# A change to a kernel

A Trainium2 kernel in Tile for eight cores. Each change is traced through the code before it is run; then its result is given, and at the end why.

## The inputs

From the reference program:

~~~python
kernel_name = 'mk_adaln_d1_jaxref_r8_e971c3'
~~~

The reference program's inputs, by name, type and shape, before any split over the cores:

~~~text
L0_attn_x: bfloat16 [1, 2048, 256]
L0_attn_w_qa: bfloat16 [256, 96]
L0_attn_q_a_norm_w: bfloat16 [96]
L0_attn_w_qb: bfloat16 [96, 3072]
L0_attn_w_kva: bfloat16 [256, 128]
L0_attn_kv_a_norm_w: bfloat16 [64]
L0_attn_w_kvb: bfloat16 [64, 4096]
L0_attn_w_o: bfloat16 [2048, 256]
L0_ffn_w_gate: bfloat16 [256, 8]
L0_ffn_wi_0: bfloat16 [8, 256, 128]
L0_ffn_wi_1: bfloat16 [8, 256, 128]
L0_ffn_wo: bfloat16 [8, 128, 256]
L0_c: bfloat16 [1, 256]
L0_wmod: bfloat16 [256, 1536]
~~~

## The kernel

This version passes the check below.

~~~python
from itertools import islice
import numpy as np
import ml_dtypes
import concourse.bass as bass
from concourse import mybir
BF = mybir.dt.bfloat16
F32 = mybir.dt.float32
ALU = mybir.AluOpType
ACTF = mybir.ActivationFunctionType
GROUPS = [list(range(8))]
S, D, H, NB = 2048, 256, 16, 16
QL, KL, DN, DR = 96, 64, 128, 64
SCALE = 1.0 / np.sqrt(192.0)
def input_shard_spec():
    ax = ("core_a", "core_b", "hbm")
    return {
        "L0_attn_w_qb": (None, ax),
        "L0_attn_w_kvb": (None, ax),
        "L0_attn_w_o": (ax, None),
    }
def _tables():
    inv = (1.0 / (10000.0 ** (np.arange(0, DR, 2, dtype=np.float32) / DR))).astype(np.float32)
    fr = np.outer(np.arange(S, dtype=np.float32), inv)
    emb = np.concatenate((fr, fr), -1)
    cos, sin = np.cos(emb), np.sin(emb)
    tok = np.concatenate((cos, sin), -1).reshape(2, 8, 8, 16, 128)
    tok = tok.transpose(2, 1, 3, 0, 4).reshape(8, 128, 2, 128)
    tra = np.stack((cos.T, sin.T), 1).reshape(DR, 2, 4, 512).transpose(2, 0, 1, 3)
    tra = np.concatenate((tra, tra), 1)
    con = np.zeros((128, 11, 128), np.float32)
    con[:, 0] = np.eye(128)
    con[:, 1] = np.triu(np.ones((128, 128)))
    con[:, 2] = -1e30 * np.tril(np.ones((128, 128)), -1)
    for e in range(8):
        con[e, 3 + e, :] = 1.0
    b = ml_dtypes.bfloat16
    return tok.astype(b), tra.astype(b), con.astype(b)
def kernel(tc, ins, outs):
    nc = tc.nc
    out = outs[0][0]
    x = ins["L0_attn_x"][0]
    tok_np, tra_np, con_np = _tables()
    tok_d = nc.inline_tensor(tok_np, name="tok_tab")
    tra_d = nc.inline_tensor(tra_np, name="tra_tab")
    con_d = nc.inline_tensor(con_np, name="con_tab")
    with tc.sbuf_pool(name="w", bufs=1) as wp, tc.sbuf_pool(name="a", bufs=2) as ap_, \
            tc.psum_pool(name="ps", bufs=1) as pp:
        def wt(shape, dt=BF, name=None):
            return wp.tile(shape, dt, name=name)
        def mm_ps(shape, dt=F32):
            return pp.tile(shape, dt, name="mm", tag="mm", bufs=2)
        pid = nc.sync.partition_id()
        xv = x.rearrange("(b r p) d -> r b p d", r=8, p=16)
        idt = wt([128, 3, 128], name="idt")
        esel = wt([128, 8, 128], name="esel")
        xt = [wt([128, D], name=f"xt{j}") for j in range(2)]
        cs = wt([128, 2, 128], name="cs")
        cT = wt([128, 2], name="cT")
        wmA = wt([128, 2, 512], name="wmA")
        wmB = wt([128, 2, 1024], name="wmB")
        wcat = wt([128, 2, 288], name="wcat")
        wqb = wt([QL, 384], name="wqb")
        wkvb = wt([KL, 512], name="wkvb")
        wo_a = wt([128, 2, 256], name="wo_a")
        wqn_b = wt([QL, 1], name="wqn_b")
        wkn_b = wt([KL, 1], name="wkn_b")
        wqn = wt([QL, 1], F32, name="wqn")
        wkn = wt([128, 1], F32, name="wkn")
        tra = [wt([128, 2, 512], name=f"tra{j}") for j in range(4)]
        wg = wt([128, 2, 8], name="wg")
        wi0 = [wt([128, 8, 128], name=f"wi0{k}") for k in range(2)]
        wi1 = [wt([128, 8, 128], name=f"wi1{k}") for k in range(2)]
        wo = wt([128, 8, 256], name="wo")
        wm = ins["L0_wmod"][:, :].rearrange("(k p) n -> p k n", p=128)
        nc.scalar.dma_start(out=cT[:], in_=ins["L0_c"][0].rearrange("(k p) -> p k", p=128))
        nc.scalar.dma_start(out=wmA[:], in_=wm[:, :, 0:512])
        nc.sync.dma_start(out=xt[0][:], in_=xv[bass.ds(pid, 1), 0:8])
        nc.sync.dma_start(out=idt[:], in_=con_d[:, 0:3, :])
        nc.sync.dma_start(out=wcat[:, :, 96:224], in_=ins["L0_attn_w_kva"][:, :].rearrange("(k p) n -> p k n", p=128))
        nc.sync.dma_start(out=wcat[:, :, 0:96], in_=ins["L0_attn_w_qa"][:, :].rearrange("(k p) n -> p k n", p=128))
        nc.sync.dma_start(out=xt[1][:], in_=xv[bass.ds(pid, 1), 8:16])
        nc.sync.dma_start(out=cs[:], in_=tok_d[bass.ds(pid, 1)].rearrange("o p j d -> (o p) j d"))
        nc.gpsimd.dma_start(out=wqn_b[:], in_=ins["L0_attn_q_a_norm_w"][:].rearrange("(p o) -> p o", o=1))
        nc.gpsimd.dma_start(out=wkn_b[:], in_=ins["L0_attn_kv_a_norm_w"][:].rearrange("(p o) -> p o", o=1))
        nc.sync.dma_start(out=wqb[:], in_=ins["L0_attn_w_qb"][:, :])
        nc.sync.dma_start(out=wkvb[:], in_=ins["L0_attn_w_kvb"][:, :])
        nc.sync.dma_start(out=tra[0][:], in_=tra_d[0])
        nc.sync.dma_start(out=tra[1][:], in_=tra_d[1])
        nc.sync.dma_start(out=wmB[:], in_=wm[:, :, 512:1536])
        nc.sync.dma_start(out=wo_a[:], in_=ins["L0_attn_w_o"][:, :].rearrange("(h p) n -> p h n", p=128))
        def after(dma, dep):
            tc.add_manual_dep(dma.ins, dep.ins.name,
                              mybir.DependencyInfo(mybir.DependencyClass.Sync, mybir.DependencyReason.DATA),
                              reason="bulk load after the gather's operands")
        bulk = [
            (tra[2][:], tra_d[2]),
            (wo[:], ins["L0_ffn_wo"][:, :, :].rearrange("e p n -> p e n")),
            (tra[3][:], tra_d[3]),
            (wg[:], ins["L0_ffn_w_gate"][:, :].rearrange("(k p) n -> p k n", p=128)),
            (wi0[0][:], ins["L0_ffn_wi_0"][:, 0:128, :].rearrange("e p m -> p e m")),
            (wi0[1][:], ins["L0_ffn_wi_0"][:, 128:256, :].rearrange("e p m -> p e m")),
            (wi1[0][:], ins["L0_ffn_wi_1"][:, 0:128, :].rearrange("e p m -> p e m")),
            (wi1[1][:], ins["L0_ffn_wi_1"][:, 128:256, :].rearrange("e p m -> p e m")),
            (esel[:], con_d[:, 3:11, :]),
        ]
        def load_after(dep):
            if bulk:
                dst, src = bulk.pop(0)
                after(nc.sync.dma_start(out=dst, in_=src), dep)
        ident = idt[:, 0]
        tri = idt[:, 1]
        nhalf = wt([128, 2], F32, name="nhalf")
        nc.gpsimd.memset(nhalf[:], -0.5)
        th = wt([128, 2], F32, name="th")
        sc2 = wt([128, 2], F32, name="sc2")
        sc = wt([128, 2], name="sc")
        def silu_c():
            nc.scalar.activation(out=th[:], in_=cT[:], func=ACTF.Tanh, scale=0.5)
            nc.vector.scalar_tensor_tensor(out=sc2[:], in0=th[:], scalar=1.0, in1=cT[:], op0=ALU.add, op1=ALU.mult)
            nc.vector.tensor_scalar(out=sc[:], in0=sc2[:], scalar1=0.5, scalar2=None, op0=ALU.mult)
        mod = wt([128, 8], F32, name="mod")
        def modcols(wm_, col0, dst):
            ps = mm_ps([128, 4])
            for m in range(4):
                for k in range(2):
                    nc.tensor.matmul(ps[:, m:m + 1], wm_[:, k, col0 + 128 * m:col0 + 128 * m + 128], sc[:, k:k + 1],
                                     start=(k == 0), stop=(k == 1))
            nc.vector.tensor_copy(out=mod[:, dst:dst + 2], in_=ps[:, 0:2])
            nc.vector.tensor_scalar(out=mod[:, dst + 2:dst + 4], in0=ps[:, 2:4], scalar1=1.0, scalar2=None, op0=ALU.add)
        def rot_cols(dst, src, n):
            d = dst.rearrange("p k (i two) -> p k i two", two=2)
            s = src.rearrange("p k (i two) -> p k i two", two=2)
            nc.gpsimd.tensor_scalar(out=d[:, :, :, 0], in0=s[:, :, :, 1], scalar1=-1.0, scalar2=0.0, op0=ALU.mult, op1=ALU.add)
            nc.gpsimd.tensor_copy(out=d[:, :, :, 1], in_=s[:, :, :, 0])
        def ln_stats(src, sl, tag, later=False):
            st = ap_.tile([128, 6], F32, name="st" + tag)
            nc.vector.bn_stats(out=st[sl], in_=src[sl])
            mv = ap_.tile([128, 2], F32, name="mv" + tag)
            nc.vector.bn_aggr(out=mv[sl], in_=st[sl])
            rs = ap_.tile([128, 1], F32, name="rs" + tag)
            nc.vector.tensor_scalar(out=rs[sl], in0=mv[sl, 1:2], scalar1=1e-5, scalar2=None, op0=ALU.add)
            if not later:
                ln_pow((mv, rs), sl)
            return mv, rs
        def ln_pow(stats, sl):
            rs = stats[1]
            nc.gpsimd.tensor_tensor(out=rs[sl], in0=rs[sl], in1=nhalf[sl, 0:1], op=ALU.pow)
        def ln_norm(src, stats, sl, tag):
            mv, rs = stats
            xn = ap_.tile([128, 256], BF, name="xn" + tag)
            nc.vector.tensor_scalar(out=xn[sl], in0=src[sl], scalar1=mv[sl, 0:1], scalar2=rs[sl], op0=ALU.subtract, op1=ALU.mult)
            return xn
        def ln_modT(xn, mi, sl, hT, psum, split, diag=None):
            if split:
                pss = [psum([128, 128], F32 if diag is not None else BF) for _ in range(2)]
            else:
                both = psum([128, 2, 128], BF)
                pss = [both[:, 0], both[:, 1]]
            for k, ps in enumerate(pss):
                if diag is not None:
                    nc.tensor.matmul(ps[:, sl], xn[sl, 128 * k:128 * k + 128], diag, start=True, stop=True)
                else:
                    nc.tensor.transpose(ps[:, sl], xn[sl, 128 * k:128 * k + 128], idt[sl, 0, sl])
            for k, ps in enumerate(pss):
                if k and split:
                    nc.scalar.activation(out=hT[k][:, sl], in_=ps[:, sl], func=ACTF.Identity, scale=mod[:, mi + 3:mi + 4],
                                         bias=mod[:, mi + 1:mi + 2])
                else:
                    nc.vector.tensor_scalar(out=hT[k][:, sl], in0=ps[:, sl], scalar1=mod[:, mi + 2 + k:mi + 3 + k],
                                            scalar2=mod[:, mi + k:mi + k + 1], op0=ALU.mult, op1=ALU.add)
        kq = [wt([128, 8, 128], name=f"kq{i}") for i in range(4)]
        va = [wt([128, 8, 72], name=f"va{j}") for j in range(2)]
        wvo_all = wt([128, 8, 256], name="wvo_all")
        ya = [wt([128, n, 256], name=f"ya{n}{k}") for k, n in enumerate((8, 8))]
        o_in = [wt([128, 8, 128], name=f"oin{g}") for g in range(2)]
        mine = [wt([128, 2, 128], name=f"mine{j}") for j in range(2)]
        kt = [wt([128, 128], name=f"kt{j}") for j in range(2)]
        kT = [wt([128, 4, 8, 16], name=f"kT{i}") for i in range(4)]
        wn = wt([96, 128], name="wn")
        wc = wt([96, 2, 64], name="wc")
        wr = wt([96, 2, 64], name="wr")
        def big(shape, dt=F32):
            return pp.tile(shape, dt, name="s", tag="s", bufs=4)
        def warm(n, cols=512):
            ps = pp.tile([128, 512], F32, name="o0")
            for _ in range(n):
                nc.tensor.matmul(ps[:, 0:cols], ident, tra[0][:, 0, 0:cols], start=True, stop=True)
        def p1_a(j):
            return ln_stats(xt[j], slice(0, 128), "p")
        def p1_b(j, stats, mid=None):
            hT = [ap_.tile([128, 128], BF, name=f"hT{k}p") for k in range(2)]
            xn = ln_norm(xt[j], stats, slice(0, 128), "p")
            if mid:
                mid()
            ln_modT(xn, 0, slice(0, 128), hT, mm_ps, True)
            return hT
        def p1_c(j, hT):
            yq, yk = big([128, 96]), big([128, 192])
            for ps, c0, c1 in ((yq, 0, 96), (yk, 96, 288)):
                for k in range(2):
                    nc.tensor.matmul(ps[:], hT[k][:], wcat[:, k, c0:c1], start=(k == 0), stop=(k == 1))
            return yq, yk
        def p1_s(y):
            yq, yk = y
            ss = ap_.tile([128, 2], F32, name="ss")
            rr = ap_.tile([128, 2], F32, name="rr")
            junk = ap_.tile([128, 96], F32, name="junk")
            nc.scalar.activation(out=junk[:], in_=yq[:], func=ACTF.Square, scale=float(96 ** -0.5), accum_out=ss[:, 0:1])
            nc.scalar.activation(out=junk[:, 0:64], in_=yk[:, 0:64], func=ACTF.Square, scale=0.125, accum_out=ss[:, 1:2])
            nc.vector.tensor_scalar(out=rr[:], in0=ss[:], scalar1=1e-6, scalar2=None, op0=ALU.add)
            return rr
        def p1_k(j, y):
            kr = ap_.tile([128, 128], F32, name="kr")
            nc.vector.tensor_tensor(out=kr[:], in0=y[1][:, 64:192], in1=cs[:, j], op=ALU.mult)
            nc.vector.tensor_tensor(out=kt[j][:, 64:128], in0=kr[:, 0:64], in1=kr[:, 64:128], op=ALU.add)
        def p1_r(rr):
            nc.gpsimd.tensor_tensor(out=rr[:], in0=rr[:], in1=nhalf[:, 0:2], op=ALU.pow)
        def p1_d(j, y, rr):
            qn = ap_.tile([128, 96], BF, name="qn")
            nc.vector.tensor_scalar(out=kt[j][:, 0:64], in0=y[1][:, 0:64], scalar1=rr[:, 1:2], scalar2=None, op0=ALU.mult)
            nc.scalar.activation(out=qn[:], in_=y[0][:], func=ACTF.Copy, scale=rr[:, 0:1])
            return qn
        def p1_e(j, qn):
            psk, psq = big([128, 2, 64], BF), big([128, 2, 64], BF)
            nc.tensor.transpose(psk[:].rearrange("p c n -> p (c n)"), kt[j][:], ident)
            nc.tensor.transpose(psq[0:96].rearrange("p c n -> p (c n)"), qn[:], ident)
            nc.vector.tensor_scalar(out=mine[j][:, :, 0:64], in0=psk[:], scalar1=wkn[:], scalar2=None, op0=ALU.mult)
            nc.scalar.activation(out=mine[j][0:96, :, 64:128], in_=psq[0:96], func=ACTF.Copy, scale=wqn[:])
        cc, sems = None, []
        def send(dst, src, **pat):
            sem = sems.pop(0)
            inc = cc.remote_dma_broadcast_einops(dst, src, remote_sem=sem, **pat)
            cc.wait_inc(sem, inc, acquire=[dst])
        def gather_v(j):
            send(va[j][:, :, 0:64], kt[j][:, 0:64], repeat="R (b p) l -> S (R p) b l", sizes=dict(p=16))
        def gather_kq(j, m):
            send(kq[2 * j + m][:], mine[j][:, m], repeat="R p f -> S p R f")
        def kview(i):
            return kq[i][:, :, 0:64].rearrange("q r (b p) -> q b r p", p=16)
        wT = wt([128, 4, 128], name="wT")
        def absorb_T():
            pq, pk = (pp.tile([128, 2, 128], BF, name=f"o{k}") for k in range(2))
            for h in range(2):
                nc.tensor.transpose(pq[:, h, 0:96], wqb[:, 192 * h:192 * h + 128], idt[0:96, 0, 0:96])
                nc.tensor.transpose(pk[:, h, 0:64], wkvb[:, 256 * h:256 * h + 128], idt[0:64, 0, 0:64])
                nc.tensor.transpose(pk[:, h, 64:128], wkvb[:, 256 * h + 128:256 * h + 256], idt[0:64, 0, 0:64])
            nc.scalar.copy(out=wT[:, 0:2, 0:96], in_=pq[:, :, 0:96])
            nc.scalar.copy(out=wT[:, 2:4], in_=pk[:])
        def absorb_mm():
            ps = pp.tile([128, 2, 64], F32, name="o1")
            for h in range(2):
                nc.tensor.matmul(ps[0:96, h], wT[:, h, 0:96], wT[:, 2 + h, 0:64], start=True, stop=True)
            return ps
        def absorb_out(ps):
            nc.scalar.copy(out=wn[:], in_=ps[0:96].rearrange("p h n -> p (h n)"))
        wog = wt([128, 8, 256], name="wog")
        ga = wt([128, 256], F32, name="ga")
        gb = wt([128, 256], F32, name="gb")
        scb = wt([128, 2, 128], name="scb")
        wkn2 = wt([128, 1], F32, name="wkn2")
        wvo = wt([128, 256], name="wvo")
        def modrow(g, col0):
            ps = mm_ps([128, 256])
            for k in range(2):
                nc.tensor.matmul(ps[:], scb[:, k], wmB[:, k, col0:col0 + 256], start=(k == 0), stop=(k == 1))
            sg = ap_.tile([128, 256], F32, name="sg")
            mg = ap_.tile([128, 256], F32, name="mg")
            nc.vector.tensor_scalar(out=sg[:], in0=ps[:], scalar1=0.0, scalar2=0.5, op0=ALU.is_ge, op1=ALU.subtract)
            nc.vector.tensor_tensor(out=mg[:], in0=ps[:], in1=sg[:], op=ALU.mult)
            nc.vector.scalar_tensor_tensor(out=g[:], in0=mg[:], scalar=0.125, in1=sg[:], op0=ALU.max, op1=ALU.mult)
        def value_out():
            modrow(ga, 0)
            yield
            ps = mm_ps([128, 256])
            for h in range(2):
                nc.tensor.matmul(ps[64 * h:64 * h + 64], wT[:, 2 + h, 64:128], wo_a[:, h], start=True, stop=True)
            nc.vector.scalar_tensor_tensor(out=wvo[:], in0=ps[:], scalar=wkn2[:], in1=ga[:], op0=ALU.mult, op1=ALU.mult)
            send(wvo_all[:], wvo[:], repeat="R p f -> S p R f")
            yield
        def ffn_weights():
            modrow(gb, 768)
            modcols(wmB, 256, 4)
            yield
            for e in range(8):
                more.append(lambda e=e: nc.gpsimd.tensor_tensor(out=wog[:, e], in0=wo[:, e], in1=gb[:], op=ALU.mult))
        qts = {}
        rcs = wt([128, 4, 2, 4, 1], F32, name="rcs")
        def qproj(i):
            qa = kq[i][0:96, :, 64:128].rearrange("q r (b p) -> q b r p", p=16)
            qt = ap_.tile([128, 2, 512], BF, name="qt", bufs=4)
            qts[i] = qt
            psum = mm_ps if i else big
            t = []
            for k, w in enumerate((wc, wr)):
                ps = psum([128, 512])
                nc.tensor.matmul(ps[:], w[:].rearrange("p h n -> p (h n)"), qa, start=True, stop=True)
                if i == 0 and k == 1:
                    pe = ap_.tile([128, 512], BF, name="pe")
                    nc.scalar.copy(out=pe[:], in_=ps[:])
                    ps = pe
                t_ = ap_.tile([128, 512], BF, name=f"t{k}")
                nc.vector.tensor_tensor(out=t_[:], in0=ps[:], in1=tra[i][:, k], op=ALU.mult)
                t.append(t_)
            yield
            pn = psum([128, 512]) if i else pp.tile([128, 512], F32, name="o1")
            nc.tensor.matmul(pn[:], wn[:], qa, start=True, stop=True)
            for h in range(2):
                if i < 2:
                    nc.scalar.copy(out=qt[0:64, h], in_=pn[64 * h:64 * h + 64])
                else:
                    nc.vector.tensor_copy(out=qt[0:64, h], in_=pn[64 * h:64 * h + 64])
                add = nc.gpsimd if i == 3 else nc.vector
                add.tensor_tensor(out=qt[64:128, h], in0=t[0][64 * h:64 * h + 64], in1=t[1][64 * h:64 * h + 64], op=ALU.add)
            yield
        okn = wt([1, 8], F32, name="okn")
        cntb = wt([128, 1], name="cntb")
        def count_safe():
            f = ap_.tile([128, 32], F32, name="f")
            r = rcs[:].rearrange("p i h s o -> p (i h s o)")
            nc.vector.tensor_scalar(out=f[:], in0=r, scalar1=float(np.exp(-60.0)), scalar2=None, op0=ALU.is_ge)
            yield
            f2 = ap_.tile([128, 32], F32, name="f2")
            cnt = ap_.tile([128, 1], F32, name="cnt")
            nc.vector.scalar_tensor_tensor(out=f2[:], in0=r, scalar=float(np.exp(50.0)), in1=f[:], op0=ALU.is_le,
                                           op1=ALU.mult, accum_out=cnt[:])
            yield
            nc.vector.tensor_copy(out=cntb[:], in_=cnt[:])
            yield
        def share_safe():
            ps = mm_ps([1, 1])
            nc.tensor.matmul(ps[:], cntb[:], ones[:], start=True, stop=True)
            mine_ok = wt([1, 1], F32, name="mine_ok")
            nc.scalar.copy(out=mine_ok[:], in_=ps[:])
            send(okn[:], mine_ok[:], repeat="R p f -> S p (R f)")
        def unsafe_flag():
            tot = ap_.tile([1, 1], F32, name="tot")
            nc.vector.reduce_sum(out=tot[:], in_=okn[:], axis=mybir.AxisListType.X)
            flag = wt([1, 1], mybir.dt.int32, name="flag")
            nc.vector.tensor_scalar(out=flag[:], in0=tot[:], scalar1=float(8 * 128 * 32), scalar2=None, op0=ALU.is_lt)
            return flag
        def o_tiles():
            ts = [pp.tile([128, 512], F32, name=f"o{h}") for h in range(2)]
            return [t[:, 0:260].rearrange("p (s l) -> p s l", l=65) for t in ts]
        def normalise(ot, on, rc):
            for h in range(2):
                recip(ot[h], rc, h)
            for h in range(2):
                scale_o(ot[h], on, rc, h)
        def recip(ot, rc, h):
            nc.vector.reciprocal(out=rc[:, h], in_=ot[:, :, 64:65])
        def scale_o(ot, on, rc, h):
            nc.vector.tensor_tensor(out=on[:, :, 64 * h:64 * h + 64], in0=ot[:, :, 0:64],
                                    in1=rc[:, h].broadcast_to([128, 4, 64]), op=ALU.mult)
        def exact(i):
            qt = qts[i]
            mx = ap_.tile([128, 8], F32, name="mx")
            for h in range(2):
                for sb in range(4):
                    part = ap_.tile([128, 4], F32, name="part")
                    for c in range(i + 1):
                        nk = 512 if c < i else 128 * sb + 128
                        ps = big([128, 512])
                        nc.tensor.matmul(ps[:, 0:nk], qt[:, h, 128 * sb:128 * sb + 128],
                                         kT[c][:].rearrange("q b r p -> q (b r p)")[:, 0:nk], start=True, stop=c < i)
                        if c == i:
                            nc.tensor.matmul(ps[:, 128 * sb:nk], idt[:, 2], ident, start=False, stop=True)
                        nc.vector.reduce_max(out=part[:, c:c + 1], in_=ps[:, 0:nk], axis=mybir.AxisListType.X)
                    nc.vector.reduce_max(out=mx[:, 4 * h + sb:4 * h + sb + 1], in_=part[:, 0:i + 1], axis=mybir.AxisListType.X)
            ng = ap_.tile([128, 8], BF, name="ng")
            nc.vector.tensor_scalar(out=ng[:], in0=mx[:], scalar1=-1.0, scalar2=None, op0=ALU.mult)
            ps = mm_ps([8, 128], BF)
            nc.tensor.transpose(ps[:], ng[:], ident)
            ngT = ap_.tile([8, 128], BF, name="ngT")
            nc.vector.tensor_copy(out=ngT[:], in_=ps[:])
            ot = o_tiles()
            for kb in range(4 * i + 4):
                j, b = divmod(kb, 8)
                r = max(0, kb - 4 * i)
                q0 = 128 * r
                kTb = kT[kb // 4][:, kb % 4].rearrange("q r p -> q (r p)")
                p = ap_.tile([128, 2, 512], BF, name="p", bufs=5)
                for h in range(2):
                    s = big([128, 512])
                    nc.tensor.matmul(s[:, q0:512], kTb, qt[:, h, q0:512], start=True, stop=False)
                    if kb >= 4 * i:
                        nc.tensor.matmul(s[:, q0:q0 + 128], ident, idt[:, 2], start=False, stop=False)
                    for sb in range(r, 4):
                        nc.tensor.matmul(s[:, 128 * sb:128 * sb + 128], esel[0:8, 4 * h + sb], ngT[:], start=False, stop=sb == 3)
                    nc.scalar.activation(out=p[:, h, q0:512], in_=s[:, q0:512], func=ACTF.Exp, scale=float(SCALE))
                for h in range(2):
                    for sb in range(r, 4):
                        nc.tensor.matmul(ot[h][:, sb], p[:, h, 128 * sb:128 * sb + 128], va[j][:, b, 0:65],
                                         start=(kb == 0 and sb == 0), stop=(kb == 4 * i + sb), skip_group_check=True)
            on = ap_.tile([128, 4, 128], BF, name="on")
            rc = rcs[:, i]
            normalise(ot, on, rc)
            dst = o_in[i // 2][64 * (i % 2):64 * (i % 2) + 64]
            send(dst, on[:], rearrange="R (S p) b l -> S (b p) R l", sizes=dict(p=16))
        def attention():
            todo, o = [], {}
            orders = [[0, 1, 2, 3], [0, 4, 1, 5, 2, 6, 7, 3], [0, 1, 8, 2, 3, 9, 4, 5, 10, 6, 11, 7],
                      [0, 1, 12, 2, 3, 4, 13, 5, 6, 7, 14, 8, 9, 15, 10, 11]]
            def mask(i, kb, p):
                if i > 1 and kb >= 4 * i:
                    q0 = 128 * (kb - 4 * i)
                    nc.gpsimd.tensor_tensor(out=p[:, :, q0:q0 + 128], in0=p[:, :, q0:q0 + 128],
                                            in1=idt[:, 1:2].broadcast_to([128, 2, 128]), op=ALU.mult)
            def av(i, kb, p):
                j, b = divmod(kb, 8)
                if kb == 0:
                    o[0] = o_tiles()
                    o[1] = ap_.tile([128, 4, 128], BF, name="on")
                ot = o[0]
                last = kb == orders[i][-1]
                on, rc = o[1], rcs[:, i]
                for h in range(2):
                    for sb in range(max(0, kb - 4 * i), 4):
                        nc.tensor.matmul(ot[h][:, sb], p[:, h, 128 * sb:128 * sb + 128], va[j][:, b, 0:65],
                                         start=(kb == 0 and sb == 0), stop=last or i == 0 and kb == sb, skip_group_check=True)
                    if last and i == 3:
                        recip(ot[h], rc, h)
                        scale_o(ot[h], on, rc, h)
                if not last:
                    return
                if i < 3:
                    normalise(ot, on, rc)
                dst = o_in[i // 2][64 * (i % 2):64 * (i % 2) + 64]
                send(dst, on[:], rearrange="R (S p) b l -> S (b p) R l", sizes=dict(p=16))
            for i in range(4):
                for t, kb in enumerate(orders[i]):
                    qt = qts[i]
                    q0 = 128 * max(0, kb - 4 * i)
                    kTb = kT[kb // 4][:, kb % 4].rearrange("q r p -> q (r p)")
                    neg = kb >= 4 * i and i < 2
                    p = ap_.tile([128, 2, 512], BF, name="p", bufs=5)
                    for h in range(2):
                        s = big([128, 512])
                        nc.tensor.matmul(s[:, q0:512], kTb, qt[:, h, q0:512], start=True, stop=not neg)
                        if neg:
                            nc.tensor.matmul(s[:, q0:q0 + 128], ident, idt[:, 2], start=False, stop=True)
                        load_after(nc.scalar.activation(out=p[:, h, q0:512], in_=s[:, q0:512], func=ACTF.Exp, scale=float(SCALE)))
                    mask(i, kb, p)
                    todo.append((i, kb, p))
                    yield i, t
                    if len(todo) > 2:
                        av(*todo.pop(0))
            while todo:
                av(*todo.pop(0))
        ones = wt([128, 1], name="ones")
        nc.vector.memset(ones[:], 1.0)
        x1s = [wt([128, 256], F32, name=f"x1{g}") for g in range(2)]
        hTs = [[wt([128, 128], name=f"hT{g}{k}") for k in range(2)] for g in range(2)]
        def project(g, sl):
            n = sl.stop - sl.start
            unit = 0.26
            tag = f"o{g}{sl.start}"
            oT = ap_.tile([128, 8, n], BF, name="oT" + tag, bufs=1)
            for q in range(2):
                ps = mm_ps([128, 4, n], BF)
                for r in range(4):
                    nc.tensor.transpose(ps[:, r], o_in[g][sl, 4 * q + r], idt[sl, 0, sl])
                nc.vector.tensor_copy(out=oT[:, 4 * q:4 * q + 4], in_=ps[:])
                if q:
                    yield
                else:
                    yield unit
            ps = mm_ps([128, 256])
            for r in range(8):
                nc.tensor.matmul(ps[sl], oT[:, r], wvo_all[:, r], start=(r == 0), stop=(r == 7))
                if r % 2 and r < 7:
                    yield unit
            nc.vector.tensor_tensor(out=x1s[g][sl], in0=ps[sl], in1=xt[g][sl], op=ALU.add)
            stats = ln_stats(x1s[g], sl, tag, True)
            yield unit
            ln_pow(stats, sl)
            yield
            yield
            xn = ln_norm(x1s[g], stats, sl, tag)
            yield
            ln_modT(xn, 4, sl, hTs[g], mm_ps, False)
            yield
        def project_last(g, sl, ps):
            n = sl.stop - sl.start
            tag = f"o{g}{sl.start}"
            oT = ap_.tile([128, 8, n], BF, name="oT" + tag, bufs=1)
            nc.tensor.matmul(ps[sl], idt[sl, 0, sl], xt[g][sl], start=True, stop=False)
            yield
            parts = [slice(0, 2), slice(2, 4), slice(4, 8)]
            pst = [big([128, r.stop - r.start, n], BF) for r in parts]
            for r, pt in zip(parts, pst):
                for k in range(r.stop - r.start):
                    nc.tensor.transpose(pt[:, k], o_in[g][sl, r.start + k], idt[sl, 0, sl])
                nc.scalar.copy(out=oT[:, r], in_=pt[:])
            yield
            for r in range(8):
                nc.tensor.matmul(ps[sl], oT[:, r], wvo_all[:, r], start=False, stop=(r == 7))
            yield
            mv, rs = ln_stats(ps, sl, tag)
            xc = ap_.tile([128, 256], BF, name="xc" + tag, bufs=1)
            nc.vector.tensor_scalar(out=xc[sl], in0=ps[sl], scalar1=mv[sl, 0:1], scalar2=None, op0=ALU.subtract)
            nc.scalar.copy(out=x1s[g][sl], in_=ps[sl])
            yield
            dg = ap_.tile([128, 128], BF, name="dg" + tag, bufs=1)
            nc.vector.tensor_scalar(out=dg[sl, sl], in0=idt[sl, 0, sl], scalar1=rs[sl], scalar2=None, op0=ALU.mult)
            ln_modT(xc, 4, sl, hTs[g], big, True, dg[sl, sl])
            yield
        def ffn(g, sl, tail=False, final=False, fill=iter(())):
            hT, x1 = hTs[g], x1s[g]
            n = sl.stop - sl.start
            ne = 512 // n
            tag = f"f{g}{sl.start}"
            psb = big if tail else mm_ps
            def small(shape, dt=F32, nm=""):
                return ap_.tile(shape, dt, name=nm + tag, bufs=1)
            def hidden(ww, es):
                hh = psb([128, es.stop - es.start, n])
                for e in range(es.start, es.stop):
                    for k in range(2):
                        nc.tensor.matmul(hh[:, e - es.start], ww[k][:, e], hT[k][:, sl], start=(k == 0), stop=(k == 1))
                return hh
            def hidden_halves(ww, q):
                hh = psb([128, ne, n])
                for e in range(ne):
                    for k in range(2):
                        nc.tensor.matmul(hh[:, e], ww[k][:, ne * q + e], hT[k][:, sl], start=(k == 0), stop=(k == 1))
                    if e == ne // 2 - 1:
                        yield 0.26
                return hh
            lg = mm_ps([128, 8])
            for k in range(2):
                nc.tensor.matmul(lg[sl], hT[k][:, sl], wg[:, k], start=(k == 0), stop=(k == 1))
            if not tail:
                ls = small([128, 8], nm="ls")
                nc.vector.tensor_copy(out=ls[sl], in_=lg[sl])
                lg = ls
            m8, ex, ee = (small([128, 8], nm=nm) for nm in ("m8", "ex", "ee"))
            gg, gs, rg = small([128, 8], BF, nm="gg"), small([128, 1], nm="gs"), small([128, 1], nm="rg")
            gT = small([8, n], BF, nm="gT")
            it = small([128, 8, n], BF, nm="it")
            nc.vector.max(out=m8[sl], in_=lg[sl])
            nc.vector.tensor_scalar(out=ex[sl], in0=lg[sl], scalar1=m8[sl, 0:1], scalar2=None, op0=ALU.subtract)
            def gates():
                nc.scalar.activation(out=ee[sl], in_=ex[sl], func=ACTF.Exp)
                nc.vector.scalar_tensor_tensor(out=gg[sl], in0=lg[sl], scalar=m8[sl, 1:2], in1=ee[sl], op0=ALU.is_ge, op1=ALU.mult,
                                               accum_out=gs[sl])
            def gate_sums():
                nc.vector.tensor_scalar(out=rg[sl], in0=gs[sl], scalar1=0.5, scalar2=None, op0=ALU.mult)
                nc.vector.reciprocal(out=rg[sl], in_=rg[sl])
            def gatesT():
                ps = mm_ps([8, n], BF)
                nc.tensor.transpose(ps[:], gg[sl], idt[sl, 0, sl])
                (nc.scalar.copy if tail else nc.vector.tensor_copy)(out=gT[:], in_=ps[:])
            def gate_rows(es):
                G = mm_ps([128, es.stop - es.start, n])
                for e in range(es.start, es.stop):
                    nc.tensor.matmul(G[:, e - es.start], esel[0:8, e], gT[:], start=True, stop=True)
                return G
            def act(tt, h0):
                nc.scalar.activation(out=tt[:], in_=h0[:], func=ACTF.Tanh, scale=0.5)
            def silu2(tt, h0):
                nc.vector.scalar_tensor_tensor(out=tt[:], in0=tt[:], scalar=1.0, in1=h0[:], op0=ALU.add, op1=ALU.mult)
            if tail:
                halves = (slice(0, 4), slice(4, 8))
                h0 = [hidden(wi0, es) for es in halves]
                h1 = [hidden(wi1, es) for es in halves]
                tt = [ap_.tile([128, 4, n], BF, name="tt") for _ in halves]
                hs = [ap_.tile([128, 4, n], BF, name="hs") for _ in halves]
                Gs = ap_.tile([128, 4, n], BF, name="Gs")
                gates()
                act(tt[0], h0[0])
                act(tt[1], h0[1])
                nc.scalar.copy(out=hs[0][:], in_=h1[0][:])
                if final:
                    gatesT()
                nc.scalar.copy(out=hs[1][:], in_=h1[1][:])
                for k in range(2):
                    silu2(tt[k], h0[k])
                yield
                if not final:
                    gatesT()
                yield
                G = [gate_rows(es) for es in halves]
                nc.scalar.copy(out=Gs[:], in_=G[1][:])
                for k in range(2):
                    nc.vector.tensor_tensor(out=tt[k][:], in0=tt[k][:], in1=hs[k][:], op=ALU.mult)
                    next(fill, None)
                for k, gr in enumerate((G[0], Gs)):
                    nc.vector.tensor_tensor(out=it[:, halves[k]], in0=tt[k][:], in1=gr[:], op=ALU.mult)
                    next(fill, None)
                gate_sums()
                yield
            else:
                bb = []
                for q in range(8 // ne):
                    h0 = yield from hidden_halves(wi0, q)
                    tt = ap_.tile([128, ne, n], BF, name="tt")
                    act(tt, h0)
                    silu2(tt, h0)
                    yield 0.26
                    if q == 0:
                        gates()
                    h1 = yield from hidden_halves(wi1, q)
                    nc.vector.tensor_tensor(out=tt[:], in0=tt[:], in1=h1[:], op=ALU.mult)
                    bb.append(tt)
                    if q == 0:
                        yield 0.26
                yield
                gatesT()
                gate_sums()
                yield
                for q in range(8 // ne):
                    G = gate_rows(slice(ne * q, ne * q + ne))
                    nc.vector.tensor_tensor(out=it[:, ne * q:ne * q + ne], in0=bb[q][:], in1=G[:], op=ALU.mult)
                    yield 0.26
            ps = psb([128, 256])
            for e in range(8):
                nc.tensor.matmul(ps[sl], it[:, e], wog[:, e], start=(e == 0), stop=(e == 7))
            ym = small([128, 256], BF, nm="ym")
            nc.vector.scalar_tensor_tensor(out=ym[sl], in0=ps[sl], scalar=rg[sl], in1=x1[sl], op0=ALU.mult, op1=ALU.add)
            m = n // 2 if final else n
            for t in range(sl.start, sl.stop, m):
                b0, b1 = t // 16, (t + m) // 16
                send(ya[g][:, b0:b1], ym[t:t + m], repeat="R (b p) f -> S (R p) b f", sizes=dict(p=16))
                r0, r1 = 1024 * g + 128 * b0, 1024 * g + 128 * b1
                nc.sync.dma_start(out=out[r0:r1].rearrange("(b q) d -> q b d", q=128), in_=ya[g][:, b0:b1])
            yield
        side, more = [], []
        credit = [0.0]
        def step(rate=0.3):
            credit[0] = min(credit[0], 0.0) + rate
            k = 0
            while k < len(side) and credit[0] > 0:
                try:
                    cost = next(side[k])
                except StopIteration:
                    side.pop(k)
                    continue
                if cost is not None:
                    credit[0] -= cost
                elif side[0] is pre[1]:
                    k += 1
                else:
                    return
        def drain(g):
            for _ in g:
                pass
        ET = mybir.EngineType
        shared = [t[:] for t in (*kq, *ya, *o_in, wvo_all, okn)] + [t[:, :, 0:64] for t in va]
        with tc.manual_schedule(engines={ET.PE, ET.Activation, ET.DVE, ET.Pool}), \
                tc.collective(replica_groups=GROUPS, shared_outs=shared, sems=16) as cc:
            sems = list(cc.sems)
            silu_c()
            for j in range(2):
                nc.gpsimd.memset(mine[j][96:128, :, 64:128], 0.0)
                nc.gpsimd.memset(va[j][:, :, 64:65], 1.0)
            for k in range(2):
                nc.vector.tensor_copy(out=scb[:, k], in_=sc[:, k:k + 1].broadcast_to([128, 128]))
            nc.vector.memset(wkn[:], 1.0)
            st0 = p1_a(0)
            modcols(wmA, 0, 0)
            rot_cols(wcat[:, :, 224:288], wcat[:, :, 160:224], 64)
            h0_ = p1_b(0, st0)
            st1 = p1_a(1)
            y0 = p1_c(0, h0_)
            rr0 = p1_s(y0)
            p1_k(0, y0)
            absorb_T()
            p1_r(rr0)
            xn1 = ln_norm(xt[1], st1, slice(0, 128), "p")
            nc.vector.tensor_copy(out=wkn[0:64], in_=wkn_b[:])
            nc.vector.tensor_copy(out=wqn[:], in_=wqn_b[:])
            for h in range(2):
                nc.vector.tensor_scalar(out=wkn2[64 * h:64 * h + 64], in0=wkn_b[:], scalar1=4.0, scalar2=None, op0=ALU.mult)
            qn0 = p1_d(0, y0, rr0)
            gather_v(0)
            h1_ = [ap_.tile([128, 128], BF, name=f"hT{k}p") for k in range(2)]
            ln_modT(xn1, 0, slice(0, 128), h1_, mm_ps, True)
            wnp = absorb_mm()
            p1_e(0, qn0)
            gather_kq(0, 0)
            gather_kq(0, 1)
            y1 = p1_c(1, h1_)
            rr1 = p1_s(y1)
            absorb_out(wnp)
            p1_k(1, y1)
            p1_r(rr1)
            wqbr = wqb[:].rearrange("p (h n) -> p h n", h=2)[:, :, 128:192]
            nc.gpsimd.tensor_copy(out=wc[:], in_=wqbr)
            rot_cols(wr[:], wqbr, 64)
            warm(4)
            qn1 = p1_d(1, y1, rr1)
            p1_e(1, qn1)
            gather_kq(1, 0)
            gather_v(1)
            gather_kq(1, 1)
            nc.vector.tensor_copy(out=kT[0][:], in_=kview(0))
            drain(qproj(0))
            def kcopies(*js):
                for i in js:
                    nc.vector.tensor_copy(out=kT[i][:], in_=kview(i))
                yield
            qp = [None] + [qproj(i) for i in (1, 2, 3)]
            pre = [project(0, slice(0, 128)), project(1, slice(0, 64)), None]
            warm(3)
            full, lo, hi = slice(0, 128), slice(0, 64), slice(64, 128)
            f0, f2, f3 = ffn(0, full), ffn(1, lo, True, fill=count_safe()), ffn(1, hi, True, True)
            side.extend((qp[1], kcopies(1), qp[2], value_out(), kcopies(2, 3), qp[3], ffn_weights(), pre[0], islice(f0, 11)))
            for i, kb in attention():
                if (i, kb) == (3, 5):
                    side.insert(0, pre[1])
                if i == 0 or 1 < kb and (i, kb) != (2, 3):
                    step(0.38 if i == 3 else 0.3)
                if i == 3 and kb in (0, 1, 2, 4, 5, 6, 8, 9):
                    more.pop(0)()
                if kb == 4 * i + 3 and i < 3:
                    drain(qp[i + 1])
            while side:
                step()
            last = pp.tile([128, 512], F32, name="o1")
            pre[2] = project_last(1, hi, last[:, 0:256])
            def warm_last(n):
                ps = pp.tile([128, 512], F32, name="o0")
                for _ in range(n):
                    nc.tensor.matmul(ps[:], ident, tra[0][:, 0], start=True, stop=True)
            next(f2)
            next(pre[2])
            drain(f0)
            next(f2)
            next(pre[2])
            next(f2)
            next(pre[2])
            next(pre[2])
            drain(f2)
            share_safe()
            warm_last(1)
            next(pre[2])
            warm_last(1)
            next(f3)
            warm_last(1)
            next(f3)
            next(f3)
            flag = unsafe_flag()
            drain(f3)
        bad = nc.values_load(flag[0:1, 0:1], min_val=0, max_val=1)
        with tc.If(bad != 0):
            with tc.collective(replica_groups=GROUPS, shared_outs=[t[:] for t in (*ya, *o_in)], sems=7) as cc:
                sems = list(cc.sems)
                for i in range(4):
                    drain(qproj(i))
                    exact(i)
                for g in range(2):
                    drain(project(g, slice(0, 128)))
                    drain(ffn(g, slice(0, 128)))
~~~

## The check

Each version is built for the chip and then run in the instruction-level simulator with its race detector on. The run must end, and the outputs must be finite and agree with the reference within bounds. A version can fail by a data race, a semaphore race, a deadlock, NaN or inf, wrong values, a read of memory that it has not written, or a refusal by the build. The simulator fills memory that was never written with NaN and refuses most reads of bytes that still belong to an earlier tile. Tile gives a tile its slot at its first write; tiles of one tag take their slots in the order in which the code first writes them, while other ready work may be reordered; a deadlock over slots is found when the kernel is built. The race detector takes semaphore waits and drains, with what follows from them, as order. Queue order serves between TensorE's matmuls and transposes, except in the row-tile case below; on another engine it does not order a compute instruction's write after an earlier compute instruction's read, whatever the distance. It also counts as data races, when nothing orders them, two engines on one PSUM bank and 32-partition quadrant, reads included; two matmuls from different row tiles of one tiling mode into one bank and quadrant; and two Pool instructions in which different Q7 cores both read or both write the same 16 partitions, the cores being counted from each operand's start partition. A wait on an engine's compute instruction covers its earlier compute instructions. Most reads of SBUF or PSUM bytes last written under another tensor's name are refused, padding included.

## Change 1, to the kernel above

~~~diff
--- before.py
+++ after.py
@@ -283,7 +283,8 @@
             yield
             for e in range(8):
                 more.append(lambda e=e: nc.gpsimd.tensor_tensor(out=wog[:, e], in0=wo[:, e], in1=gb[:], op=ALU.mult))
-        qts = {}
+        qts, qparts = {}, {}
+        kr0 = wt([64, 128], name="kr0")
         rcs = wt([128, 4, 2, 4, 1], F32, name="rcs")
         def qproj(i):
             qa = kq[i][0:96, :, 64:128].rearrange("q r (b p) -> q b r p", p=16)
@@ -301,6 +302,7 @@
                 t_ = ap_.tile([128, 512], BF, name=f"t{k}")
                 nc.vector.tensor_tensor(out=t_[:], in0=ps[:], in1=tra[i][:, k], op=ALU.mult)
                 t.append(t_)
+            qparts[i] = t
             yield
             pn = psum([128, 512]) if i else pp.tile([128, 512], F32, name="o1")
             nc.tensor.matmul(pn[:], wn[:], qa, start=True, stop=True)
@@ -435,7 +437,13 @@
                     p = ap_.tile([128, 2, 512], BF, name="p", bufs=5)
                     for h in range(2):
                         s = big([128, 512])
-                        nc.tensor.matmul(s[:, q0:512], kTb, qt[:, h, q0:512], start=True, stop=not neg)
+                        if i + kb:
+                            nc.tensor.matmul(s[:, q0:512], kTb, qt[:, h, q0:512], start=True, stop=not neg)
+                        else:
+                            nc.tensor.matmul(s[:], kTb[0:64], qt[0:64, h], start=True, stop=False)
+                            rows = slice(64 * h, 64 * h + 64)
+                            for t_ in qparts[0]:
+                                nc.tensor.matmul(s[:], kTb[rows] if h else kr0[:], t_[rows], start=False, stop=False)
                         if neg:
                             nc.tensor.matmul(s[:, q0:q0 + 128], ident, idt[:, 2], start=False, stop=True)
                         load_after(nc.scalar.activation(out=p[:, h, q0:512], in_=s[:, q0:512], func=ACTF.Exp, scale=float(SCALE)))
@@ -694,6 +702,7 @@
             gather_v(1)
             gather_kq(1, 1)
             nc.vector.tensor_copy(out=kT[0][:], in_=kview(0))
+            nc.vector.tensor_copy(out=kr0[:], in_=kT[0][64:128, 0].rearrange("q r p -> q (r p)"))
             drain(qproj(0))
             def kcopies(*js):
                 for i in js:
~~~

### Trace

1. The hunks in order.
- Hunk 1: adds the dict `qparts` and the SBUF tile `kr0`, [64, 128] bf16 in pool `w` (256 bytes per partition).
- Hunk 2: `qparts[i] = t` keeps the two rope products, tags `t0` and `t1`, each [128, 512] bf16 with the pool default of 2 slots.
- Hunk 3: in `attention()`, the score matmul of `i == 0, kb == 0` becomes three matmuls per head into the tile `s` (tag `s`, 4 slots, one 2 KiB bank each). `h = 0` uses `kTb[0:64]`, then `kr0` twice; `h = 1` uses `kTb[0:64]`, then `kTb[64:128]` twice.
- Hunk 4: a VectorE copy fills `kr0` from `kT[0][64:128, 0]`, before `drain(qproj(0))`.

2. Hunks 1 and 4: who writes `kr0`? `nc.vector.tensor_copy(out=kr0[:], in_=kT[0][64:128, 0].rearrange("q r p -> q (r p)"))`. `kT[0]` is [128, 4, 8, 16], so the source is [64, 8·16] = [64, 128], equal to the output. The line before it, `tensor_copy(out=kT[0][:], in_=kview(0))`, writes all of `kT[0]`. Both run on VectorE, and this is a read after write through one tile, which gets a semaphore from the tracked access history. One SBUF input starts at partition 64 and the output at 0; there is no second tensor input, so the two-input quadrant hazard does not arise. All 64 × 128 elements are written under the name `kr0` before any matmul reads them.

3. Hunk 2: do `t[0]` and `t[1]` survive until the new reads? `qproj(0)` first-writes slot 0 of `t0` and `t1`, `qproj(1)` slot 1, and `qproj(2)` would take slot 0 again. The new reads are coded in the first attention trip, before its `yield i, t`, and `qp[1]` first advances in a `step` after that yield. So `qproj(2)`'s writes come later in code, and the release of slot 0 waits for its readers, the new matmuls among them. Those matmuls need nothing from `qproj(2)`, so no cycle over slots forms. In the second collective, `qproj(i)` rewrites `qparts`, but `exact` reads only `qts`. This closes.

4. Hunk 3, condition and shapes. `if i + kb` is false only for `i = 0, kb = 0`. There `q0 = 0` and `neg` is true. `kTb` is `kT[0][:, 0]` viewed as [128, 128].
- First matmul: stationary [64, 128], moving `qt[0:64, h]` [64, 512], output [128, 512] fp32, exactly one bank.
- Rope at `h = 0`: `kr0` [64, 128] with `t_[0:64]`, both starting at partition 0.
- Rope at `h = 1`: `kTb[64:128]` with `t_[64:128]`, both starting at partition 64.
Each pair starts on the same partition, and all operands are bf16 SBUF. At `kb = 1` the old full-height matmul runs unchanged. Legality closes.

5. Hunk 3, values. `qproj` forms `qt[64:128, h] = t[0][64h:64h+64] + t[1][64h:64h+64]`. The new code contracts the same key rows 64..127 with each summand and lets PSUM add them: for `h = 0` through the copy `kr0`, for `h = 1` directly. The sum equals the old score apart from skipping one bf16 rounding. `start=True` stands on the first matmul only, and its output covers the whole bank on all four quadrants, so the later ones accumulate. The mask `matmul(s[:, 0:128], ident, idt[:, 2], start=False, stop=True)` adds at the end. Done in program order, the values are right.

6. Hunk 3, `h = 0`: which rows of the array do the three matmuls use? Every operand starts at partition 0 with K = 64, so all three sit on row tile 0 of the 64-row mode, and write one bank. Matmuls of the same row tile keep queue order. The mask then uses K = 128, a full-height matmul, which is another tiling mode and not another row tile of the same mode. Nothing is wrong at `h = 0`, and `kr0` is exactly what keeps the rope part on row tile 0.

7. Hunk 3, `h = 1`: the same question. The first matmul `matmul(s[:], kTb[0:64], qt[0:64, h], start=True, stop=False)` starts at partition 0 with K = 64: rows 0..63. The next, with `rows = slice(64, 128)`, is `matmul(s[:], kTb[rows], t_[rows], start=False, stop=False)`: rows 64..127. The Trainium skill's TensorE page says the row tile follows from where the operands start in SBUF, so these are two different row tiles of one 64-row mode. Both write the same `s`, all 512 columns and all four quadrants of one bank.

8. Does anything order that pair? They stand next to each other on TensorE with no instruction between. The second's operands are `kT[0]` and `t[0]`, both from VectorE work finished earlier and independent of the first matmul, so no wait on them can imply that the first matmul has completed. Tile gives two TensorE instructions queue order only, and that does not serve across row tiles. The Trainium skill's PSUM page states that different row tiles may not access one PSUM bank at the same time, that software must synchronise them, and that such writes raise the collision error or give silently wrong sums. Is the accumulation itself an order? No: the flags decide add or overwrite per column and quadrant, and carry no wait. The check lists exactly this pair as a data race.

9. Does a passing line already hold the same pattern? `project_last` with `sl = 64..127` uses row tile 64 for its residual and transposes, and then writes `ps[sl]` with K = 128 projections; no two 64-row tiles meet there. `absorb_T` puts K = 96 and K = 64 transposes in separate tiles `pq` and `pk`, all starting at partition 0. So the new `h = 1` pair is new in kind.

10. Remaining places. The `h = 0` and `h = 1` tiles `s` are two slots, hence two banks, so the row-64 matmuls of `h = 1` share no bank with those of `h = 0`. The Exp activation reads `s` after its last matmul through a tracked cross-engine dependence. No semaphore of the collective is touched, and `sems` keeps its count.

11. Weighing. Space, shapes, slots, written bytes and arithmetic all hold. One fault is certain on every schedule: in the first attention trip, head 1, the row-tile-0 and row-tile-64 matmuls write one bank and all its quadrants with only queue order between them. It is met early in attention, before any output. The forecast is a data race in PSUM.

Verdict before the run: it fails with a data race (chance of passing: 4 in 100).

### Result

The version failed with a data race.

~~~text
concourse.bass_interp.WorkerRaceCondition: Worker process crashed during simulation: 1 (exit code 1), 2 (exit code 1), 3 (exit code 1), 4 (exit code 1), 5 (exit code 1), 6 (exit code 1), 7 (exit code 1), 8 (exit code 1)
Worker 1 raised bass_rust.PsumBankConflict: PSUM bank conflict (core 0): PE WRITE(s_375) and the earlier PE WRITE(s_375) both use PSUM bank 3, partitions 0-31, and nothing orders them: the earlier instruction is PE instruction #94 and engine PE is only synchronized with PE instructions through #78. PSUM collision: two Tensor Engine matmuls from different row tiles (stationary operands at SBUF partitions 0 and 64, tiling mode 64x128) write the same PSUM bank quadrant (partitions 0-127 and 0-127) without ordering. The PE array runs different row tiles of one tiling mode concurrently; on trn2 thi [cut]
Prior Instruction I-376 :  PE Matmult wait:S[Activation_88]>=17 out=[dt.float32@s_375_set:[[512, 128], [1, 512]]] in=[dt.bfloat16@qt_346_set+512:[[1024, 64], [1, 512]], dt.bfloat16@kT0_168_set:[[512, 64], [1, 128]]] start_tensor_calc=True stop_tensor_calc=False tile_size=(64, 128) tile_position=(0, 0) ldweights=False  layer=timed_kernel
Current Instruction I-377 :  PE Matmult out=[dt.float32@s_375_set:[[512, 128], [1, 512]]] in=[dt.bfloat16@t0_349_set+32768:[[512, 64], [1, 512]], dt.bfloat16@kT0_168_set+32768:[[512, 64], [1, 128]]] start_tensor_calc=False stop_tensor_calc=False tile_size=(64, 128) tile_position=(64, 0) ldweights=False  layer=timed_kernel
Prior Instruction Traceback:
File "kernel.py", line 717, in kernel
for i, kb in attention():
File "kernel.py", line 443, in attention
nc.tensor.matmul(s[:], kTb[0:64], qt[0:64, h], start=True, stop=False)
~~~

## Trying a fix

Steps 7 and 8 found it: in head 1 of the first trip, I-376 (`kTb[0:64]`, tile_position (0, 0)) and I-377 (`kTb[rows]`, tile_position (64, 0)) both write `s_375` in bank 3, with PE synchronized only through #78. A full-height rope operand avoids the second row tile.

~~~diff
--- before.py
+++ after.py
@@ -286,4 +286,5 @@
         qts, qparts = {}, {}
         kr0 = wt([64, 128], name="kr0")
+        kr1 = wt([128, 128], name="kr1")
         rcs = wt([128, 4, 2, 4, 1], F32, name="rcs")
         def qproj(i):
@@ -442,7 +443,7 @@
                         else:
                             nc.tensor.matmul(s[:], kTb[0:64], qt[0:64, h], start=True, stop=False)
-                            rows = slice(64 * h, 64 * h + 64)
+                            rows = slice(0, 128 if h else 64)
                             for t_ in qparts[0]:
-                                nc.tensor.matmul(s[:], kTb[rows] if h else kr0[:], t_[rows], start=False, stop=False)
+                                nc.tensor.matmul(s[:], (kr1 if h else kr0)[:], t_[rows], start=False, stop=False)
                         if neg:
                             nc.tensor.matmul(s[:, q0:q0 + 128], ident, idt[:, 2], start=False, stop=True)
@@ -704,4 +705,6 @@
             nc.vector.tensor_copy(out=kT[0][:], in_=kview(0))
             nc.vector.tensor_copy(out=kr0[:], in_=kT[0][64:128, 0].rearrange("q r p -> q (r p)"))
+            nc.vector.memset(kr1[0:64], 0.0)
+            nc.vector.tensor_copy(out=kr1[64:128], in_=kT[0][64:128, 0].rearrange("q r p -> q (r p)"))
             drain(qproj(0))
             def kcopies(*js):
~~~

Head 1 now runs one 64-row matmul at row 0, then full-height ones. Head 0 already ran that sequence of modes, ending in its mask, before the message. The zero rows of `kr1` cancel head 0's finite products in `t_`, so the score is unchanged, and every row of both operands is written. `kr1` costs 256 bytes per partition and no PSUM. The remaining risk is a later fault that the early stop hid. Chance of passing: 90 in 100.

The patched version passed the check.

The pass shows no race, deadlock or wrong value in the patched version on the paths that the simulator ran with these inputs; it was not run on a chip. The patch cures the fault: head 1's two rope matmuls become full-height, so no row tile 64 writes `s`. It keeps the change's direct sum in PSUM for both heads. It gives up head 1's half-height rope matmuls, half of whose rows now multiply zeros, and 256 bytes per partition.

## Why change 1 failed

The deciding rule is in the check and in the Trainium skill's PSUM page: queue order does not order two row tiles of one tiling mode on one bank and quadrant, so software must. Before the change each head's score in this first trip was one 128-row matmul, followed by a 128-row mask matmul, so queue order sufficed.

A chip would be harmed if the two overlap: the PSUM page measured error 1004 for such writes at 4 or more fp32 columns per matmul, and here there are 512. This kernel on a chip: not run.

The trace in hindsight. Step 7 decided it by reading two row tiles off the start partitions, and step 8 by finding no wait between them; the message bears out both. Step 6 is borne out in that the first conflict reported is head 1's. The failing run stopped before the sums of step 5 could be tested; the patched version, which adds the same summands in PSUM, then agreed with the reference within bounds. Both versions were built and reached simulation, so no deadlock over slots was found, as step 3 expected. No second fault showed.

To carry over. When one contraction is split into partial-height matmuls that accumulate into one PSUM tile, check the start partition of each stationary and moving operand: pieces of one tiling mode starting at 0 and 64 are different row tiles, and queue order alone does not order their writes to one bank and quadrant. The same holds for any two such matmuls, whether or not they accumulate or write the same columns.
